# A change to a kernel

A Trainium2 kernel in raw Bass. Each change is traced through the code before it is run; then its result is given, and at the end why.

## The inputs

From the reference program:

~~~python
kernel_name = 'mk_xattn_seq_d1_seqx_r4_661fa9'
~~~

The reference program's inputs, by name, type and shape:

~~~text
x: float32 [32, 256, 256]
ctx_768: float32 [32, 256, 192]
L0_xattn_Wq1: float32 [256, 1024]
L0_xattn_Wk1: float32 [256, 1024]
L0_xattn_Wv1: float32 [256, 1024]
L0_xattn_Wo1: float32 [1024, 256]
L0_xattn_bo1: float32 [256]
L0_xattn_Wq2: float32 [256, 1024]
L0_xattn_Wk2: float32 [192, 1024]
L0_xattn_Wv2: float32 [192, 1024]
L0_xattn_Wo2: float32 [1024, 256]
L0_xattn_bo2: float32 [256]
L0_xattn_Wp: float32 [256, 2048]
L0_xattn_bp: float32 [2048]
L0_xattn_W2: float32 [1024, 256]
L0_xattn_b2: float32 [256]
L0_xattn_g1: float32 [256]
L0_xattn_be1: float32 [256]
L0_xattn_g2: float32 [256]
L0_xattn_be2: float32 [256]
L0_xattn_g3: float32 [256]
L0_xattn_be3: float32 [256]
~~~

## The kernel

This version passes the check below. Parts that the changes do not touch are left out, as marked.

~~~python
from contextlib import ExitStack
import concourse.bass as bass
from concourse import mybir
F32 = mybir.dt.float32
F32R = mybir.dt.float32r
ALU = mybir.AluOpType
ACT = mybir.ActivationFunctionType
AX_X = mybir.AxisListType.X
P = 128
DIM = 256
KT = DIM // P
SEQ = 256
TT = SEQ // P
HEADS = 16
DHEAD = 64
INNER = HEADS * DHEAD
PAIRS = HEADS // 2
CTX = 192
FF = 4 * DIM
EPS = 1e-5
SCALE = DHEAD ** -0.5
HEAD_ROWS = (slice(0, DHEAD), slice(DHEAD, P))
RING = 4
SCORES, EXPS, NORMED, TURNED, LOADED, WEIGHTED, PROJECTED = 1, 2, 3, 4, 6, 6, 8
QUAD = 32
QUADS = P // QUAD
TURN = 2 * TT * TT * QUAD
TURN_CONTEXT, TURN_H = 2, 4
V_COLS = INNER // 4
FIRST, LOOP, LAST, DRAIN = range(4)
def counts(c):
    return not isinstance(c, int) or c > 0
def sequences(nc, eng, n, step):
    for p in range(0, PAIRS, 2):
        step(0, p, FIRST)
    with nc.Fori(1, n - 1, engines=[eng.engine], hint_back_edge=True) as b:
        for p in range(0, PAIRS, 2):
            step(b, p, LOOP)
    for p in range(0, PAIRS, 2):
        step(n - 1, p, LAST)
    for p in range(0, PROJECTED, 2):
        step(n, p, DRAIN)
def alive(part, p, lag):
    return p >= lag if part == FIRST else p < lag if part == DRAIN else True
def make_identity(nc, pool, ident, made):
    pool.memset(ident[:], 0.0).then_inc(made, 1)
    pool.wait_ge(made, 1)
    pool.affine_select(out=ident[:], in_=ident[:], compare_op=ALU.not_equal, fill=1.0, base=0,
                       pattern=[[-1, P]], channel_multiplier=1).then_inc(made, 1)
WEIGHTS = ("wq", "wk", "wv", "wo")
W_COLS = KT * INNER
class AttentionWeights:
    def __init__(self, buffer, loaded, sources, prefetched):
        self.buffer, self.loaded, self.prefetched = buffer, loaded, prefetched
        self.sources = dict(zip(WEIGHTS, sources))
    def raw(self, w):
        i = WEIGHTS.index(w)
        return self.buffer[:, i * W_COLS:(i + 1) * W_COLS]
    def count(self, w):
        return 48 if self.sources[w].shape[0] == CTX else 16
# ... lines 61 to 75 left out
    def load(self, sp):
        sp.dma_start(self.raw_wp, self.wp.rearrange("(k p) n -> p k n", p=P)).then_inc(self.loaded["wp"], 16)
        sp.dma_start(self.raw_w2, self.w2.rearrange("(k p) n -> p k n", p=P)).then_inc(self.loaded["w2"], 16)
def attention(nc, tag, x_in, ctx_in, x_out, weights, bo, gamma, beta, prefetch, yout, y_stored, before):
    n = x_in.shape[0]
    cross = ctx_in is not None
    with ExitStack() as es:
        def sb(name, shape, dt):
            return es.enter_context(nc.sbuf_tensor(tag + name, shape, dt))
        def bank(name, banks=1):
            return es.enter_context(nc.psum_tensor(tag + name, [P, banks * 512], F32))
        def sem(name):
            return es.enter_context(nc.semaphore(tag + name))
# ... lines 89 to 113 left out
            c_t = sb("c_t", [P, KT, SEQ], F32)
            c_hi = sb("c_hi", [P, KT, SEQ], F32R)
# ... lines 116 to 122 left out
        turns = nc.dram_tensor(tag + "turns", [PAIRS, QUADS, QUAD, QUADS, TURN], F32).ap()
# ... lines 124 to 132 left out
        ps_misc = bank("ps_misc")
# ... lines 134 to 154 left out
        c_transposed = sem("c_transposed")
        c_t_ready = sem("c_t_ready")
        c_hi_ready = sem("c_hi_ready")
        c_ready = sem("c_ready")
# ... lines 159 to 162 left out
        v_ready = sem("v_ready")
# ... lines 164 to 169 left out
        turn_stored = [sem("turn_stored0"), sem("turn_stored1")]
        turn_loaded = [sem(f"turn_loaded{i}") for i in range(RING)]
        pv_done = sem("pv_done")
        o_hi_ready = sem("o_hi_ready")
        o_ready = sem("o_ready")
        wo_done = sem("wo_done")
        y_added = sem("y_added")
        def rows(seq):
            return seq.rearrange("(t p) d -> p t d", p=P)
        def stored_count(b, q):
            return 16 * QUADS * (PAIRS // 2 * b + q // 2 + 1)
        block = es.enter_context(nc.Block())
        @block.sync
        def _(sp):
            def load_context(b):
                c = rows(ctx_in[b])
                sp.dma_start(ct[:, :, 0:CTX], c).then_inc(ctx_loaded, 16)
                sp.dma_start(ct[:, :, CTX:DIM], c[:, :, P:CTX]).then_inc(ctx_loaded, 16)
            sp.dma_start(xt[:], rows(x_in[0])).then_inc(x_loaded, 16)
            if cross:
                load_context(0)
            if not weights.prefetched:
                weights.load(sp)
            def load_next(b):
                sp.wait_ge(xnorm_ready, b)
                sp.dma_start(xt[:], rows(x_in[b])).then_inc(x_loaded, 16)
                if cross:
                    sp.wait_ge(c_transposed, b)
                    load_context(b)
            def load_residual(b):
                sp.dma_start(xres[:], rows(x_in[b])).then_inc(residual_loaded, 16)
            def store(b):
                sp.wait_ge(y_added, b + 1)
                sp.dma_start(rows(x_out[b]), yout[:]).then_inc(y_stored, 16)
            def store_turn(b, p):
                s = PAIRS * b + p - TURNED
                slot = (p - TURNED) % PAIRS
                sp.wait_ge(turned, s + 1)
                for i in range(QUADS):
                    sp.dma_start(turns[slot, :, :, i].rearrange("j k n -> k j n"),
                                 blocks[QUAD * i:QUAD * (i + 1), slot % 2].rearrange("k (j n) -> k j n", j=QUADS)
                                 ).then_inc(turn_stored[slot % 2], 16)
            def load_turn(b, p):
                slot = (p - LOADED) % PAIRS
                sp.wait_ge(turn_stored[slot % 2], stored_count(b, p - LOADED))
                sp.dma_start(probs_t[:, slot % RING], turns[slot].rearrange("j k i n -> (j k) (i n)")
                             ).then_inc(turn_loaded[slot % RING], 16)
            def step(b, p, part):
                for pair in (p, p + 1):
                    if alive(part, pair, LOADED):
                        load_turn(b, pair)
                if part in (FIRST, LOOP) and p == 0:
                    load_next(b + 1)
                for pair in (p, p + 1):
                    if alive(part, pair, TURNED):
                        store_turn(b, pair)
                if part == FIRST and p == 2:
                    prefetch(sp)
                if part in (LOOP, LAST) and p == 6:
                    store(b - 1)
                    sp.wait_ge(y_stored, 16 * b)
                    load_residual(b)
            load_residual(0)
            if before is not None:
                sp.wait_ge(before, 16 * n)
            sequences(nc, sp, n, step)
            store(n - 1)
        @block.gpsimd
        def _(pool):
# ... lines 239 to 242 left out
            def norm_power(b):
                pool.wait_ge(meanvar_ready, TT * (b + 1))
                if counts(c := b):
                    pool.wait_ge(xnorm_ready, c)
                pool.tensor_tensor(var_eps[:], meanvar[:, :, 1], eps[:], ALU.add).then_inc(var_ready, 1)
                pool.wait_ge(var_ready, b + 1)
                pool.tensor_tensor(rstd[:], var_eps[:], minus_half[:], ALU.pow).then_inc(rstd_ready, 1)
            def norm_apply(b):
                pool.wait_ge(rstd_ready, b + 1)
                if counts(c := b):
                    pool.wait_ge(h_transposed, c)
                mean = meanvar[:, :, 0:1].to_broadcast([P, TT, DIM])
                pool.tensor_tensor(xnorm[:], xt[:], mean, ALU.subtract).then_inc(centred, 1)
                pool.wait_ge(centred, b + 1)
                pool.tensor_tensor(xnorm[:], xnorm[:], rstd[:].unsqueeze(2).to_broadcast([P, TT, DIM]),
                                   ALU.mult).then_inc(xnorm_ready, 1)
            def low_h(b):
                pool.wait_ge(h_hi_ready, b + 1)
                pool.tensor_tensor(h_lo[:], h_t[:], h_hi[:].bitcast(F32), ALU.subtract).then_inc(h_ready, 1)
            def low_context(b):
                pool.wait_ge(c_hi_ready, b + 1)
                pool.wait_ge(h_ready, b + 1)
                pool.tensor_tensor(c_lo[:], c_t[:, 0], c_hi[:, 0].bitcast(F32), ALU.subtract).then_inc(c_ready, 1)
            def residual(b):
                pool.wait_ge(residual_loaded, 16 * (b + 1))
                bias = bo_row[:].unsqueeze(1).to_broadcast([P, TT, DIM])
                pool.tensor_tensor(xres[:], xres[:], bias, ALU.add).then_inc(xres_ready, 1)
            def normalise(b, p):
                s = PAIRS * b + p - NORMED
                slot = (p - NORMED) % RING
                pool.wait_ge(inv_ready, s + 1)
                scale = row_inv[:, slot].unsqueeze(2).to_broadcast([P, 2 * TT, SEQ])
                tile = probs[:, slot % 2].rearrange("p h t k -> p (h t) k")
                pool.tensor_tensor(tile, tile, scale, ALU.mult).then_inc(probs_ready, 1)
            def step(b, p, part):
                for pair in (p, p + 1):
                    if alive(part, pair, NORMED):
                        normalise(b, pair)
                if part != FIRST and p == 0:
                    residual(b - 1)
                if part in (FIRST, LOOP) and p == 2:
                    norm_power(b + 1)
                    norm_apply(b + 1)
                if part in (FIRST, LOOP) and p == 6:
                    low_h(b + 1)
                    if cross:
                        low_context(b + 1)
            norm_power(0)
            norm_apply(0)
            low_h(0)
            if cross:
                low_context(0)
            pool.wait_ge(h_ready, 1)
            pool.wait_ge(w_hi_ready, 4)
            pool.tensor_tensor(w_lo["wo"][:], weights.raw("wo"), w_hi["wo"][:].bitcast(F32),
                               ALU.subtract).then_inc(wo_ready, 1)
            pool.wait_ge(consts_loaded, 48)
            sequences(nc, pool, n, step)
        @block.scalar
        def _(act):
# ... lines 303 to 306 left out
            def weight_high(w):
                act.wait_ge(weights.loaded[w], weights.count(w))
                act.activation(w_hi[w][:], weights.raw(w), ACT.Copy,
                               scale=SCALE if w == "wq" else 1.0).then_inc(w_hi_ready, 1)
            def exps(s, slot, h):
                act.wait_ge(neg_max_ready, 2 * s + h + 1)
                if counts(c := s - 1):
                    act.wait_ge(turned, c)
                for t in range(TT):
                    i = TT * h + t
                    last = act.activation(probs[:, slot % 2, h, t], scores[:, slot % 2, h, t], ACT.Exp,
                                          bias=neg_max[:, slot % 2, i:i + 1],
                                          accum_out=row_sum[:, slot, i:i + 1])
                last.then_inc(exps_done, 1)
            def scale_shift(b):
                act.wait_ge(h_transposed, b + 1)
                if counts(c := b):
                    act.wait_ge(h_ready, c)
                for k in range(KT):
                    last = act.activation(h_t[:, k], ps_misc[:, k * SEQ:(k + 1) * SEQ], ACT.Identity,
                                          bias=beta_c[:, k:k + 1], scale=gamma_c[:, k:k + 1])
                last.then_inc(h_t_ready, 1)
            def high_h(b):
                act.wait_ge(h_t_ready, b + 1)
                if counts(c := PAIRS * b):
                    act.wait_ge(qk_done, c)
                if counts(c := PAIRS // 2 * b):
                    act.wait_ge(v_done, c)
                act.activation(h_hi[:], h_t[:], ACT.Copy).then_inc(h_hi_ready, 1)
            def high_context(b):
                act.wait_ge(c_t_ready, b + 1)
                if counts(c := PAIRS * b):
                    act.wait_ge(qk_done, c)
                if counts(c := PAIRS // 2 * b):
                    act.wait_ge(v_done, c)
                act.activation(c_hi[:], c_t[:], ACT.Copy).then_inc(c_hi_ready, 1)
            def copy_v(b, p):
                quarter = p // 2
                act.wait_ge(v_done, PAIRS // 2 * b + quarter + 1)
                if counts(c := PAIRS * (b - 1) + p + 2):
                    act.wait_ge(pv_done, c)
                act.activation(v[:, :, quarter * V_COLS:(quarter + 1) * V_COLS],
                               ps_misc[:].rearrange("p (t n) -> p t n", n=V_COLS), ACT.Copy).then_inc(v_ready, 1)
            def high_o(b, p):
                act.wait_ge(pv_done, PAIRS * b + p - PROJECTED + 2)
                act.activation(o_hi[:].rearrange("p s q -> p (s q)"), ps_o[:], ACT.Copy).then_inc(o_hi_ready, 1)
            def high_parts(g, p):
                act.wait_ge(qk_done, g + 1)
                if counts(c := g - 1):
                    act.wait_ge(scores_done, c)
                act.activation(qk_hi[:, p % 2], ps_qk[:], ACT.Copy).then_inc(qk_hi_ready, 1)
            def step(b, p, part):
                g = PAIRS * b + p
                if alive(part, p, PROJECTED):
                    high_o(b, p)
                if part != DRAIN:
                    high_parts(g, p)
                if alive(part, p, EXPS):
                    for h in range(2):
                        exps(g - EXPS, (p - EXPS) % RING, h)
                if part != DRAIN:
                    copy_v(b, p)
                    if part in (FIRST, LOOP) and p == TURN_H:
                        scale_shift(b + 1)
                    if part in (FIRST, LOOP) and p == 6:
                        high_h(b + 1)
                        if cross:
                            high_context(b + 1)
                    high_parts(g + 1, p + 1)
                if alive(part, p + 1, EXPS):
                    for h in range(2):
                        exps(g + 1 - EXPS, (p + 1 - EXPS) % RING, h)
            weight_high("wq")
            weight_high("wk")
            act.wait_ge(consts_loaded, 48)
            scale_shift(0)
            high_h(0)
            if cross:
                high_context(0)
            weight_high("wv")
            weight_high("wo")
            sequences(nc, act, n, step)
        @block.vector
        def _(dve):
            def norm_stats(b):
                dve.wait_ge(x_loaded, 16 * (b + 1))
                for t in range(TT):
                    nc.vector.bn_stats(stats[:, t], xt[:, t]).then_inc(stats_ready, 1)
                dve.wait_ge(stats_ready, TT * (b + 1))
                nc.vector.memset(pause[:], 0.0)
                for t in range(TT):
                    nc.vector.bn_aggr(meanvar[:, t], stats[:, t]).then_inc(meanvar_ready, 1)
            def context_copy(b):
                dve.wait_ge(c_transposed, b + 1)
                nc.vector.tensor_copy(c_t[:].rearrange("p k q -> p (k q)"), ps_misc[:]).then_inc(c_t_ready, 1)
            def output(b):
                dve.wait_ge(wo_done, PAIRS * (b + 1))
                dve.wait_ge(xres_ready, b + 1)
                nc.vector.tensor_tensor(yout[:].rearrange("p t d -> p (t d)"), ps_y[:],
                                        xres[:].rearrange("p t d -> p (t d)"), ALU.add).then_inc(y_added, 1)
            def low_context(b):
                dve.wait_ge(c_hi_ready, b + 1)
                nc.vector.tensor_tensor(c_hi[64:P, 1], c_t[64:P, 1], c_hi[64:P, 1].bitcast(F32),
                                        ALU.subtract).then_inc(c_ready, 1)
            def maxima(s, slot, h):
                r = slice(TT * h, TT * h + TT)
                dve.wait_ge(scores_done, s + 1)
                nc.vector.tensor_reduce(neg_max[:, slot, r], scores[:, slot, h], AX_X, ALU.max,
                                        negate=True).then_inc(neg_max_ready, 1)
            def low_parts(g, p):
                slot = p % 2
                dve.wait_ge(qk_hi_ready, g + 1)
                if counts(c := g - 1):
                    dve.wait_ge(scores_done, c)
                nc.vector.tensor_tensor(qk_lo[:, slot], ps_qk[:], qk_hi[:, slot].bitcast(F32),
                                        ALU.subtract).then_inc(qk_ready, 1)
            def turn(b, p):
                s = PAIRS * b + p - TURNED
                slot = (p - TURNED) % 2
                dve.wait_ge(probs_ready, s + 1)
                if counts(c := stored_count(b, p - TURNED - 2)):
                    dve.wait_ge(turn_stored[slot], c)
                nc.vector.transpose(blocks[:, slot].rearrange("p (j a q) -> p a j q", j=QUADS, q=QUAD),
                                    probs[:, slot].rearrange("p h t (k j q) -> p (h t k) j q", j=QUADS, q=QUAD)
                                    ).then_inc(turned, 1)
            def inverse(b, p):
                s = PAIRS * b + p - NORMED
                slot = (p - NORMED) % RING
                dve.wait_ge(exps_done, 2 * s + 2)
                nc.vector.reciprocal(row_inv[:, slot], row_sum[:, slot]).then_inc(inv_ready, 1)
            def low_o(b, p):
                dve.wait_ge(o_hi_ready, PAIRS // 2 * b + (p - PROJECTED) // 2 + 1)
                nc.vector.tensor_tensor(o_lo[:].rearrange("p s q -> p (s q)"), ps_o[:],
                                        o_hi[:].rearrange("p s q -> p (s q)").bitcast(F32),
                                        ALU.subtract).then_inc(o_ready, 1)
            def step(b, p, part):
                g = PAIRS * b + p
                if alive(part, p, NORMED):
                    inverse(b, p)
                if alive(part, p, PROJECTED):
                    low_o(b, p)
                if alive(part, p, TURNED):
                    turn(b, p)
                if part != DRAIN:
                    low_parts(g, p)
                if part != FIRST and p == 6:
                    output(b - 1)
                if alive(part, p + 1, TURNED):
                    turn(b, p + 1)
                if alive(part, p + 1, NORMED):
                    inverse(b, p + 1)
                if part in (FIRST, LOOP) and p == 2:
                    norm_stats(b + 1)
                if alive(part, p, SCORES):
                    maxima(g - SCORES, (p - SCORES) % 2, 0)
                if part != DRAIN:
                    low_parts(g + 1, p + 1)
                if part in (FIRST, LOOP) and p == TURN_CONTEXT and cross:
                    context_copy(b + 1)
                if alive(part, p, SCORES):
                    maxima(g - SCORES, (p - SCORES) % 2, 1)
                if part in (FIRST, LOOP) and p == 6 and cross:
                    low_context(b + 1)
                if alive(part, p + 1, SCORES):
                    for h in range(2):
                        maxima(g + 1 - SCORES, (p + 1 - SCORES) % 2, h)
            norm_stats(0)
            if cross:
                context_copy(0)
            for i, w in enumerate(("wq", "wk", "wv")):
                if w == "wv" and cross:
                    low_context(0)
                dve.wait_ge(w_hi_ready, i + 1)
                if w == "wq":
                    nc.vector.scalar_tensor_tensor(w_lo[w][:], weights.raw(w), SCALE, w_hi[w][:].bitcast(F32),
                                                   ALU.mult, ALU.subtract).then_inc(w_ready, 1)
                else:
                    nc.vector.tensor_tensor(w_lo[w][:], weights.raw(w), w_hi[w][:].bitcast(F32),
                                            ALU.subtract).then_inc(w_ready, 1)
            sequences(nc, dve, n, step)
        @block.tensor
        def _(pe):
# ... lines 489 to 509 left out
            def project_v(b, p, part):
                quarter = p // 2
                if counts(c := PAIRS // 2 * b + quarter):
                    pe.wait_ge(v_ready, c)
                if cross and part in (FIRST, LOOP) and p == TURN_CONTEXT + 2:
                    pe.wait_ge(c_t_ready, b + 2)
                if part in (FIRST, LOOP) and p == TURN_H + 2:
                    pe.wait_ge(h_t_ready, b + 2)
                if part == FIRST and p == 0:
                    pe.wait_ge(w_ready, 3)
                passes = list(terms(not cross, "wv"))
                for t in range(TT):
                    for j, (a, m) in enumerate(passes):
                        last = nc.tensor.matmul(ps_misc[:, t * V_COLS:(t + 1) * V_COLS], a[:, t * P:(t + 1) * P],
                                                m[:, quarter * V_COLS:(quarter + 1) * V_COLS],
                                                start=j == 0, stop=j == len(passes) - 1)
                last.then_inc(v_done, 1)
# ... lines 527 to 532 left out
            def transpose_h(b):
                pe.wait_ge(xnorm_ready, b + 1)
                if counts(c := PAIRS // 2 * b - 1):
                    pe.wait_ge(v_ready, c)
                if cross:
                    pe.wait_ge(c_t_ready, b + 1)
                transposes(xnorm, h_transposed)
            def transpose_context(b):
                pe.wait_ge(ctx_loaded, 32 * (b + 1))
                if counts(c := PAIRS // 2 * b - 2):
                    pe.wait_ge(v_ready, c)
                transposes(ct, c_transposed)
            def project_qk(b, p):
                pe.wait_ge(h_hi_ready, b + 1)
                if counts(c := PAIRS * b + p):
                    pe.wait_ge(qk_ready, c)
                project_pair(ps_qk[:, 0:SEQ], p, True, "wq", b + 1 if p == 0 else None)
                if cross:
                    pe.wait_ge(c_ready, 2 * (b + 1))
                project_pair(ps_qk[:, SEQ:2 * SEQ], p, not cross, "wk").then_inc(qk_done, 1)
            def score(b, p):
                s = PAIRS * b + p - SCORES
                slot = (p - SCORES) % 2
                pe.wait_ge(qk_ready, s + 1)
                if counts(c := 2 * (s - 1)):
                    pe.wait_ge(exps_done, c)
                passes = ((qk_hi, qk_hi), (qk_lo, qk_hi), (qk_hi, qk_lo))
                for i, (q, k) in enumerate(passes):
                    for t in range(TT):
                        for h in range(2):
                            rows = HEAD_ROWS[h]
                            last = nc.tensor.matmul(scores[:, slot, h, t], q[rows, slot, t * P:(t + 1) * P],
                                                    k[rows, slot, SEQ:2 * SEQ], start=i == 0 and t == 0,
                                                    stop=i == len(passes) - 1 and t == TT - 1,
                                                    skip_group_check=True)
                last.then_inc(scores_done, 1)
            def weigh(b, p):
                q = (p - WEIGHTED) % PAIRS
                seq = b if p >= WEIGHTED else b - 1
                pe.wait_ge(v_ready, PAIRS // 2 * seq + q // 2 + 1)
                if counts(c := PAIRS // 2 * b + (p - WEIGHTED) // 2):
                    pe.wait_ge(o_ready, c)
                slot = (p - WEIGHTED) % RING
                pe.wait_ge(turn_loaded[slot], 16 * (PAIRS // RING * b + (p - WEIGHTED) // RING + 1))
                turned_t = probs_t[:, slot].rearrange("p (i h t k q) -> p h k t i q", h=2, t=TT, k=TT, q=QUAD)
                half = q % 2
                for k in range(TT):
                    for h in range(2):
                        c = (2 * q + h) * DHEAD
                        last = nc.tensor.matmul(
                            ps_o[DHEAD * h:DHEAD * (h + 1), half * SEQ:(half + 1) * SEQ],
                            v[:, k, c:c + DHEAD], turned_t[:, h, k], start=k == 0 and half == 0,
                            stop=k == TT - 1 and half == 1, skip_group_check=True)
                last.then_inc(pv_done, 1)
            def project_out(b, p):
                q = p % PAIRS
                if q == 0:
                    pe.wait_ge(wo_ready, 1)
                pe.wait_ge(o_ready, PAIRS // 2 * b + (p - PROJECTED) // 2 + 1)
                for t in range(TT):
                    for i, (a, m) in enumerate(((o_hi, wo_hi), (o_lo, wo_hi), (o_hi, wo_lo))):
                        last = nc.tensor.matmul(ps_y[:, t * DIM:(t + 1) * DIM], a[:, q % 2, t * P:(t + 1) * P],
                                                m[:, q], start=q == 0 and t == 0 and i == 0,
                                                stop=q == PAIRS - 1 and t == TT - 1 and i == 2,
                                                skip_group_check=True)
                last.then_inc(wo_done, 1)
            def step(b, p, part):
                if part != DRAIN:
                    project_qk(b, p)
                    project_v(b, p, part)
                for pair in (p, p + 1):
                    if alive(part, pair, PROJECTED):
                        project_out(b, pair)
                if part != DRAIN:
                    project_qk(b, p + 1)
                if part in (FIRST, LOOP) and p == TURN_CONTEXT and cross:
                    transpose_context(b + 1)
                if part in (FIRST, LOOP) and p == TURN_H:
                    transpose_h(b + 1)
                for pair in (p, p + 1):
                    if alive(part, pair, SCORES):
                        score(b, pair)
                for pair in (p, p + 1):
                    if alive(part, pair, WEIGHTED):
                        weigh(b, pair)
            pe.wait_ge(ident_made, 2)
            if cross:
                transpose_context(0)
            transpose_h(0)
            pe.wait_ge(w_ready, 2)
            sequences(nc, pe, n, step)
GROUP = 2
GT = GROUP * TT
GTOK = GROUP * SEQ
HT = FF // P
WP_PARTS = (slice(FF, FF + 512), slice(0, 512), slice(FF + 512, 2 * FF), slice(512, FF))
DOWN = 2
def feed_forward(nc, tag, x_in, x_out, weights, bp, b2, gamma, beta, before):
    n = x_in.shape[0] // GROUP
    with ExitStack() as es:
        def sb(name, shape, dt):
            return es.enter_context(nc.sbuf_tensor(tag + name, shape, dt))
        def bank(name, banks=1):
            return es.enter_context(nc.psum_tensor(tag + name, [P, banks * 512], F32))
        def sem(name):
            return es.enter_context(nc.semaphore(tag + name))
# ... lines 639 to 674 left out
        y_stored = sem("y_stored")
# ... lines 676 to 695 left out
        def rows(group):
            return group.rearrange("(t p) d -> p t d", p=P)
        def groups(eng, step):
            for j in range(HT):
                step(0, 0, j, FIRST)
# ... lines 701 to 711 left out
        def _(sp):
            def load(b, parity):
# ... lines 714 to 716 left out
                sp.dma_start(xt[:, parity], rows(x_in[b])).then_inc(x_loaded[parity], 16)
            def store(b):
                sp.wait_ge(y_added, 2 * (b + 1))
                sp.dma_start(rows(x_out[b]), yout[:]).then_inc(y_stored, 16)
            load(0, 0)
            sp.wait_ge(before, 16 * GROUP * n)
# ... lines 723 to 731 left out
            for b in range(n - 3, n):
                store(b)
            sp.wait_ge(y_stored, 16 * n)
        @block.gpsimd
        def _(pool):
# ... lines 737 to 739 left out
            def norm_power(b):
                pool.wait_ge(var_ready, b + 1)
                if counts(c := b):
                    pool.wait_ge(xnorm_ready, c)
                pool.tensor_tensor(rstd[:], var_eps[:], minus_half[:], ALU.pow).then_inc(rstd_ready, 1)
            def residual(b, parity):
                pool.wait_ge(x_loaded[parity], 8 * (b - parity) + 16)
                if counts(c := 2 * b):
                    pool.wait_ge(y_added, c)
                if counts(c := 16 * b):
                    pool.wait_ge(y_stored, c)
                bias = b2_row[:].unsqueeze(1).to_broadcast([P, GT, DIM])
                pool.tensor_tensor(xres[:], xt[:, parity], bias, ALU.add).then_inc(xres_ready, 1)
# ... lines 753 to 762 left out
        def _(act):
# ... lines 764 to 769 left out
            for cols in WP_PARTS:
                act.activation(wp_hi[:, :, cols], weights.raw_wp[:, :, cols], ACT.Copy).then_inc(w_hi_ready, 1)
            act.wait_ge(weights.loaded["w2"], 16)
            act.activation(w2_hi[:], weights.raw_w2, ACT.Copy).then_inc(w_hi_ready, 1)
            act.wait_ge(consts_loaded, 64)
            def step(b, parity, j, part):
                if part == DRAIN:
                    return
                i = HT * b + j
                slot = j % 2
                act.wait_ge(gate_done, i + 1)
                if counts(c := i - 1):
                    act.wait_ge(gated_ready, c)
                act.activation(gelu[:, slot], ps_gate[slot][:], ACT.Gelu,
                               bias=bp_c[:, HT + j:HT + j + 1]).then_inc(gelu_ready, 1)
                act.wait_ge(gated_ready, i + 1)
                if counts(c := i - 1):
                    act.wait_ge(down_done, c)
                act.activation(u_hi[:, slot], gated[:, slot], ACT.Copy).then_inc(u_hi_ready, 1)
            groups(act, step)
        @block.vector
        def _(dve):
            def norm_stats(b, parity):
                dve.wait_ge(x_loaded[parity], 8 * (b - parity) + 16)
                for t in range(GT):
                    nc.vector.bn_stats(stats[:, t], xt[:, parity, t]).then_inc(stats_ready, 1)
                dve.wait_ge(stats_ready, GT * (b + 1))
                nc.vector.memset(pause[:], 0.0)
                for t in range(GT):
                    nc.vector.bn_aggr(meanvar[:, t], stats[:, t]).then_inc(meanvar_ready, 1)
                dve.wait_ge(meanvar_ready, GT * (b + 1))
                nc.vector.tensor_scalar(var_eps[:], meanvar[:, :, 1], EPS, None, ALU.add).then_inc(var_ready, 1)
            def norm_apply(b, parity):
                dve.wait_ge(rstd_ready, b + 1)
                if counts(c := b):
                    dve.wait_ge(h_transposed, c)
                for t in range(GT):
                    last = nc.vector.tensor_scalar(xnorm[:, t], xt[:, parity, t], meanvar[:, t, 0:1], rstd[:, t:t + 1],
                                                   ALU.subtract, ALU.mult)
                last.then_inc(xnorm_ready, 1)
            def scale_shift(b):
                dve.wait_ge(h_transposed, b + 1)
                for k in range(KT):
                    last = nc.vector.tensor_scalar(h_t[:, k], ps_ht[:, k * GTOK:(k + 1) * GTOK], gamma_c[:, k:k + 1],
                                                   beta_c[:, k:k + 1], ALU.mult, ALU.add)
                last.then_inc(h_t_ready, 1)
            def split_h(b, parity):
                dve.wait_ge(h_t_ready, b + 1)
                if counts(c := HT * (b - 1)):
                    dve.wait_ge(a_done, c)
                nc.vector.tensor_copy(h_hi[:, parity], h_t[:]).then_inc(h_hi_ready, 1)
                dve.wait_ge(h_hi_ready, b + 1)
                nc.vector.tensor_tensor(h_lo[:, parity], h_t[:], h_hi[:, parity].bitcast(F32),
                                        ALU.subtract).then_inc(h_ready, 1)
            norm_stats(0, 0)
            norm_apply(0, 0)
            for i, cols in enumerate(WP_PARTS):
# ... lines 827 to 831 left out
                nc.vector.tensor_tensor(wp_lo[:, :, cols], weights.raw_wp[:, :, cols], wp_hi[:, :, cols].bitcast(F32),
                                        ALU.subtract).then_inc(w_ready, 1)
            dve.wait_ge(w_hi_ready, len(WP_PARTS) + 1)
            nc.vector.tensor_tensor(w2_lo[:], weights.raw_w2, w2_hi[:].bitcast(F32), ALU.subtract).then_inc(w_ready, 1)
            def step(b, parity, j, part):
                i = HT * b + j
                slot = j % 2
                if part != DRAIN:
                    dve.wait_ge(a_done, i + 1)
                    dve.wait_ge(gelu_ready, i + 1)
                    if counts(c := i - 1):
                        dve.wait_ge(u_ready, c)
                    nc.vector.scalar_tensor_tensor(gated[:, slot], ps_a[slot][:], bp_c[:, j:j + 1], gelu[:, slot],
                                                   ALU.add, ALU.mult).then_inc(gated_ready, 1)
                if j == DOWN - 1 and part != FIRST:
                    dve.wait_ge(down_done, HT * b)
                    dve.wait_ge(xres_ready, b)
                    for half in range(2):
                        r = slice(half * TT, (half + 1) * TT)
                        nc.vector.tensor_tensor(yout[:, r].rearrange("p t d -> p (t d)"),
                                                ps_y[:, half * 512:(half + 1) * 512],
                                                xres[:, r].rearrange("p t d -> p (t d)"),
                                                ALU.add).then_inc(y_added, 1)
                if part != DRAIN:
                    dve.wait_ge(u_hi_ready, i + 1)
                    if counts(c := i - 1):
                        dve.wait_ge(down_done, c)
                    nc.vector.tensor_tensor(u_lo[:, slot], gated[:, slot], u_hi[:, slot].bitcast(F32),
                                            ALU.subtract).then_inc(u_ready, 1)
                if part in (FIRST, LOOP):
                    if j == 2:
                        norm_stats(b + 1, 1 - parity)
                    if j == 3:
                        norm_apply(b + 1, 1 - parity)
                    if j == 5:
                        scale_shift(b + 1)
                    if j == 6:
                        split_h(b + 1, 1 - parity)
            groups(dve, step)
        @block.tensor
        def _(pe):
            def transpose_h(b):
                pe.wait_ge(xnorm_ready, b + 1)
                if counts(c := b):
                    pe.wait_ge(h_t_ready, c)
                for k in range(KT):
                    for t in range(GT):
                        last = nc.tensor.transpose(ps_ht[:, k * GTOK + t * P:k * GTOK + (t + 1) * P],
                                                   xnorm[:, t, k * P:(k + 1) * P], ident[:])
                last.then_inc(h_transposed, 1)
            def up(out, column, parity, done):
# ... lines 883 to 885 left out
                last.then_inc(done, 1)
            def step(b, parity, j, part):
                i = HT * b + j
                slot = j % 2
                if part != DRAIN:
                    pe.wait_ge(h_ready, b + 1)
                    if part == FIRST and j % 4 == 0:
                        pe.wait_ge(w_ready, 2 * (j // 4 + 1))
                    if counts(c := i - 1):
                        pe.wait_ge(gelu_ready, c)
                    up(ps_gate[slot][:], FF + j * P, parity, gate_done)
                    if counts(c := i - 1):
                        pe.wait_ge(gated_ready, c)
                    up(ps_a[slot][:], j * P, parity, a_done)
                if alive(part, j, DOWN):
                    q = (j - DOWN) % HT
                    pe.wait_ge(u_ready, i - DOWN + 1)
                    if part == FIRST and q == 0:
                        pe.wait_ge(w_ready, len(WP_PARTS) + 1)
                    if q == 0:
                        if counts(c := 2 * b):
                            pe.wait_ge(y_added, c)
                    for t in range(GT):
                        for s, (a, m) in enumerate(((u_hi, w2_hi), (u_lo, w2_hi), (u_hi, w2_lo))):
                            last = nc.tensor.matmul(ps_y[:, t * DIM:(t + 1) * DIM], a[:, q % 2, t * P:(t + 1) * P],
                                                    m[:, q], start=q == 0 and t % 2 == 0 and s == 0,
                                                    stop=q == HT - 1 and t % 2 == 1 and s == 2,
                                                    skip_group_check=True)
                    last.then_inc(down_done, 1)
                if part in (FIRST, LOOP) and j == 4:
                    transpose_h(b + 1)
# ... lines 917 to 919 left out
_W = "L0_xattn_"
_INS = ["x", "ctx_768"] + [_W + w for w in (
    "Wq1", "Wk1", "Wv1", "Wo1", "bo1", "Wq2", "Wk2", "Wv2", "Wo2", "bo2", "Wp", "bp", "W2", "b2",
    "g1", "be1", "g2", "be2", "g3", "be3")]
def block_program(nc, a, out):
    x1 = nc.dram_tensor("after_self_attention", a["x"].shape, F32).ap()
    x2 = nc.dram_tensor("after_cross_attention", a["x"].shape, F32).ap()
    w = {k[len(_W):]: v for k, v in a.items() if k.startswith(_W)}
    with ExitStack() as es:
        raw = [es.enter_context(nc.sbuf_tensor(f"raw{i}", [P, len(WEIGHTS) * W_COLS], F32)) for i in range(2)]
        def loaded(tag, names):
            return {k: es.enter_context(nc.semaphore(f"{tag}loaded_{k}")) for k in names}
# ... lines 932 to 934 left out
        yout = [es.enter_context(nc.sbuf_tensor(f"yout{i}", [P, TT, DIM], F32)) for i in range(2)]
        stored = [es.enter_context(nc.semaphore(tag + "y_stored")) for tag in ("self_", "cross_")]
# ... lines 937 to 941 left out
def kernel(**inputs):
# ... lines 943 to 947 left out
    for name in _INS:
        arrays["in_" + name] = np.ascontiguousarray(inputs[name])
        aps[name] = nc.dram_tensor("in_" + name, arrays["in_" + name].shape, F32, kind="ExternalInput").ap()
    out = nc.dram_tensor("out", arrays["in_x"].shape, F32, kind="ExternalOutput").ap()
# ... lines 952 to 955 left out
~~~

## The check

Each version is built for the chip and then run in the instruction-level simulator with its race detector on. The run must end, and the outputs must be finite and agree with the reference within bounds. A version can fail by a data race, a semaphore race, a deadlock, NaN or inf, wrong values, a read of memory that it has not written, or a refusal by the build. The simulator fills memory that was never written with NaN and refuses most reads of bytes that still belong to an earlier tile.

## Change 1, to the kernel above

~~~diff
--- before.py
+++ after.py
@@ -21,7 +21,7 @@
 SCALE = DHEAD ** -0.5
 HEAD_ROWS = (slice(0, DHEAD), slice(DHEAD, P))
 RING = 4
-SCORES, EXPS, NORMED, TURNED, LOADED, WEIGHTED, PROJECTED = 1, 2, 3, 4, 6, 6, 8
+SCORES, EXPS, NORMED, TURNED_EVEN, TURNED_ODD, LOADED, WEIGHTED, PROJECTED, SUMMED = 2, 2, 2, 2, 4, 6, 8, 8, 16
 QUAD = 32
 QUADS = P // QUAD
 TURN = 2 * TT * TT * QUAD
@@ -31,15 +31,17 @@
 def counts(c):
     return not isinstance(c, int) or c > 0
 def sequences(nc, eng, n, step):
-    for p in range(0, PAIRS, 2):
-        step(0, p, FIRST)
-    with nc.Fori(1, n - 1, engines=[eng.engine], hint_back_edge=True) as b:
+    for b in range(2):
+        for p in range(0, PAIRS, 2):
+            step(b, p, FIRST)
+    with nc.Fori(2, n - 1, engines=[eng.engine], hint_back_edge=True) as b:
         for p in range(0, PAIRS, 2):
             step(b, p, LOOP)
     for p in range(0, PAIRS, 2):
         step(n - 1, p, LAST)
     for p in range(0, PROJECTED, 2):
         step(n, p, DRAIN)
+    step(n + 1, 0, DRAIN)
 def alive(part, p, lag):
     return p >= lag if part == FIRST else p < lag if part == DRAIN else True
 def make_identity(nc, pool, ident, made):
@@ -176,6 +178,10 @@
         y_added = sem("y_added")
         def rows(seq):
             return seq.rearrange("(t p) d -> p t d", p=P)
+        def live(part, b, p, lag):
+            if part == FIRST:
+                return PAIRS * b + p >= lag
+            return PAIRS * (b - n) + p < lag if part == DRAIN else True
         def stored_count(b, q):
             return 16 * QUADS * (PAIRS // 2 * b + q // 2 + 1)
         block = es.enter_context(nc.Block())
@@ -201,34 +207,37 @@
             def store(b):
                 sp.wait_ge(y_added, b + 1)
                 sp.dma_start(rows(x_out[b]), yout[:]).then_inc(y_stored, 16)
-            def store_turn(b, p):
-                s = PAIRS * b + p - TURNED
-                slot = (p - TURNED) % PAIRS
+            def store_turn(b, p, lag):
+                s = PAIRS * b + p - lag
+                slot = (p - lag) % PAIRS
                 sp.wait_ge(turned, s + 1)
                 for i in range(QUADS):
                     sp.dma_start(turns[slot, :, :, i].rearrange("j k n -> k j n"),
                                  blocks[QUAD * i:QUAD * (i + 1), slot % 2].rearrange("k (j n) -> k j n", j=QUADS)
                                  ).then_inc(turn_stored[slot % 2], 16)
-            def load_turn(b, p):
+            def load_turn(b, p, part):
                 slot = (p - LOADED) % PAIRS
+                if part == DRAIN:
+                    sp.wait_ge(pv_done, PAIRS * b + p - LOADED - RING + 1)
                 sp.wait_ge(turn_stored[slot % 2], stored_count(b, p - LOADED))
                 sp.dma_start(probs_t[:, slot % RING], turns[slot].rearrange("j k i n -> (j k) (i n)")
                              ).then_inc(turn_loaded[slot % RING], 16)
             def step(b, p, part):
                 for pair in (p, p + 1):
-                    if alive(part, pair, LOADED):
-                        load_turn(b, pair)
+                    if live(part, b, pair, LOADED):
+                        load_turn(b, pair, part)
                 if part in (FIRST, LOOP) and p == 0:
                     load_next(b + 1)
-                for pair in (p, p + 1):
-                    if alive(part, pair, TURNED):
-                        store_turn(b, pair)
-                if part == FIRST and p == 2:
+                if p == 2 and live(part, b, p, SUMMED):
+                    store(b - 2)
+                    sp.wait_ge(y_stored, 16 * (b - 1))
+                    load_residual(b - 1)
+                if live(part, b, p + 1, TURNED_ODD):
+                    store_turn(b, p + 1, TURNED_ODD)
+                if live(part, b, p, TURNED_EVEN):
+                    store_turn(b, p, TURNED_EVEN)
+                if part == FIRST and b == 0 and p == 2:
                     prefetch(sp)
-                if part in (LOOP, LAST) and p == 6:
-                    store(b - 1)
-                    sp.wait_ge(y_stored, 16 * b)
-                    load_residual(b)
             load_residual(0)
             if before is not None:
                 sp.wait_ge(before, 16 * n)
@@ -263,6 +272,10 @@
                 pool.wait_ge(c_hi_ready, b + 1)
                 pool.wait_ge(h_ready, b + 1)
                 pool.tensor_tensor(c_lo[:], c_t[:, 0], c_hi[:, 0].bitcast(F32), ALU.subtract).then_inc(c_ready, 1)
+                pool.wait_ge(c_ready, 2 * b + 1)
+                pool.tensor_tensor(c_hi[64:P, 1], c_t[64:P, 1], c_hi[64:P, 1].bitcast(F32),
+                                   ALU.subtract).then_inc(c_ready, 1)
+                pool.wait_ge(c_ready, 2 * b + 2)
             def residual(b):
                 pool.wait_ge(residual_loaded, 16 * (b + 1))
                 bias = bo_row[:].unsqueeze(1).to_broadcast([P, TT, DIM])
@@ -275,18 +288,18 @@
                 tile = probs[:, slot % 2].rearrange("p h t k -> p (h t) k")
                 pool.tensor_tensor(tile, tile, scale, ALU.mult).then_inc(probs_ready, 1)
             def step(b, p, part):
-                for pair in (p, p + 1):
-                    if alive(part, pair, NORMED):
-                        normalise(b, pair)
-                if part != FIRST and p == 0:
-                    residual(b - 1)
-                if part in (FIRST, LOOP) and p == 2:
+                if part != DRAIN and p == 0 and counts(b):
+                    low_h(b)
+                    if cross:
+                        low_context(b)
+                if part in (FIRST, LOOP) and p == 4:
                     norm_power(b + 1)
                     norm_apply(b + 1)
-                if part in (FIRST, LOOP) and p == 6:
-                    low_h(b + 1)
-                    if cross:
-                        low_context(b + 1)
+                if p == 6 and live(part, b, p, PROJECTED):
+                    residual(b - 1)
+                for pair in (p, p + 1):
+                    if live(part, b, pair, NORMED):
+                        normalise(b, pair)
             norm_power(0)
             norm_apply(0)
             low_h(0)
@@ -326,6 +339,9 @@
                     last = act.activation(h_t[:, k], ps_misc[:, k * SEQ:(k + 1) * SEQ], ACT.Identity,
                                           bias=beta_c[:, k:k + 1], scale=gamma_c[:, k:k + 1])
                 last.then_inc(h_t_ready, 1)
+            def context_copy(b):
+                act.wait_ge(c_transposed, b + 1)
+                act.activation(c_t[:].rearrange("p k q -> p (k q)"), ps_misc[:], ACT.Copy).then_inc(c_t_ready, 1)
             def high_h(b):
                 act.wait_ge(h_t_ready, b + 1)
                 if counts(c := PAIRS * b):
@@ -357,25 +373,29 @@
                 act.activation(qk_hi[:, p % 2], ps_qk[:], ACT.Copy).then_inc(qk_hi_ready, 1)
             def step(b, p, part):
                 g = PAIRS * b + p
-                if alive(part, p, PROJECTED):
+                even, odd = (p - EXPS) % RING, (p + 1 - EXPS) % RING
+                if part != DRAIN and p == 0 and counts(b):
+                    high_h(b)
+                    if cross:
+                        high_context(b)
+                if part in (FIRST, LOOP) and p == TURN_CONTEXT + 2 and cross:
+                    context_copy(b + 1)
+                if part in (FIRST, LOOP) and p == TURN_H + 2:
+                    scale_shift(b + 1)
+                if live(part, b, p, EXPS):
+                    for h in range(2):
+                        exps(g - EXPS, even, h)
+                if live(part, b, p, PROJECTED):
                     high_o(b, p)
+                if live(part, b, p + 1, EXPS):
+                    exps(g + 1 - EXPS, odd, 0)
                 if part != DRAIN:
                     high_parts(g, p)
-                if alive(part, p, EXPS):
-                    for h in range(2):
-                        exps(g - EXPS, (p - EXPS) % RING, h)
+                if live(part, b, p + 1, EXPS):
+                    exps(g + 1 - EXPS, odd, 1)
                 if part != DRAIN:
                     copy_v(b, p)
-                    if part in (FIRST, LOOP) and p == TURN_H:
-                        scale_shift(b + 1)
-                    if part in (FIRST, LOOP) and p == 6:
-                        high_h(b + 1)
-                        if cross:
-                            high_context(b + 1)
                     high_parts(g + 1, p + 1)
-                if alive(part, p + 1, EXPS):
-                    for h in range(2):
-                        exps(g + 1 - EXPS, (p + 1 - EXPS) % RING, h)
             weight_high("wq")
             weight_high("wk")
             act.wait_ge(consts_loaded, 48)
@@ -404,10 +424,6 @@
                 dve.wait_ge(xres_ready, b + 1)
                 nc.vector.tensor_tensor(yout[:].rearrange("p t d -> p (t d)"), ps_y[:],
                                         xres[:].rearrange("p t d -> p (t d)"), ALU.add).then_inc(y_added, 1)
-            def low_context(b):
-                dve.wait_ge(c_hi_ready, b + 1)
-                nc.vector.tensor_tensor(c_hi[64:P, 1], c_t[64:P, 1], c_hi[64:P, 1].bitcast(F32),
-                                        ALU.subtract).then_inc(c_ready, 1)
             def maxima(s, slot, h):
                 r = slice(TT * h, TT * h + TT)
                 dve.wait_ge(scores_done, s + 1)
@@ -420,11 +436,11 @@
                     dve.wait_ge(scores_done, c)
                 nc.vector.tensor_tensor(qk_lo[:, slot], ps_qk[:], qk_hi[:, slot].bitcast(F32),
                                         ALU.subtract).then_inc(qk_ready, 1)
-            def turn(b, p):
-                s = PAIRS * b + p - TURNED
-                slot = (p - TURNED) % 2
+            def turn(b, p, lag):
+                s = PAIRS * b + p - lag
+                slot = (p - lag) % 2
                 dve.wait_ge(probs_ready, s + 1)
-                if counts(c := stored_count(b, p - TURNED - 2)):
+                if counts(c := stored_count(b, p - lag - 2)):
                     dve.wait_ge(turn_stored[slot], c)
                 nc.vector.transpose(blocks[:, slot].rearrange("p (j a q) -> p a j q", j=QUADS, q=QUAD),
                                     probs[:, slot].rearrange("p h t (k j q) -> p (h t k) j q", j=QUADS, q=QUAD)
@@ -441,41 +457,33 @@
                                         ALU.subtract).then_inc(o_ready, 1)
             def step(b, p, part):
                 g = PAIRS * b + p
-                if alive(part, p, NORMED):
+                if live(part, b, p, SCORES):
+                    for h in range(2):
+                        maxima(g - SCORES, 0, h)
+                if live(part, b, p + 1, TURNED_ODD):
+                    turn(b, p + 1, TURNED_ODD)
+                if live(part, b, p, SCORES):
+                    maxima(g + 1 - SCORES, 1, 0)
                     inverse(b, p)
-                if alive(part, p, PROJECTED):
+                    maxima(g + 1 - SCORES, 1, 1)
+                if p == 0 and live(part, b, p, SUMMED):
+                    output(b - 2)
+                if live(part, b, p, PROJECTED):
                     low_o(b, p)
-                if alive(part, p, TURNED):
-                    turn(b, p)
                 if part != DRAIN:
                     low_parts(g, p)
-                if part != FIRST and p == 6:
-                    output(b - 1)
-                if alive(part, p + 1, TURNED):
-                    turn(b, p + 1)
-                if alive(part, p + 1, NORMED):
+                if live(part, b, p, SCORES):
                     inverse(b, p + 1)
+                if live(part, b, p, TURNED_EVEN):
+                    turn(b, p, TURNED_EVEN)
                 if part in (FIRST, LOOP) and p == 2:
                     norm_stats(b + 1)
-                if alive(part, p, SCORES):
-                    maxima(g - SCORES, (p - SCORES) % 2, 0)
                 if part != DRAIN:
                     low_parts(g + 1, p + 1)
-                if part in (FIRST, LOOP) and p == TURN_CONTEXT and cross:
-                    context_copy(b + 1)
-                if alive(part, p, SCORES):
-                    maxima(g - SCORES, (p - SCORES) % 2, 1)
-                if part in (FIRST, LOOP) and p == 6 and cross:
-                    low_context(b + 1)
-                if alive(part, p + 1, SCORES):
-                    for h in range(2):
-                        maxima(g + 1 - SCORES, (p + 1 - SCORES) % 2, h)
             norm_stats(0)
             if cross:
                 context_copy(0)
             for i, w in enumerate(("wq", "wk", "wv")):
-                if w == "wv" and cross:
-                    low_context(0)
                 dve.wait_ge(w_hi_ready, i + 1)
                 if w == "wq":
                     nc.vector.scalar_tensor_tensor(w_lo[w][:], weights.raw(w), SCALE, w_hi[w][:].bitcast(F32),
@@ -568,10 +576,7 @@
                 last.then_inc(scores_done, 1)
             def weigh(b, p):
                 q = (p - WEIGHTED) % PAIRS
-                seq = b if p >= WEIGHTED else b - 1
-                pe.wait_ge(v_ready, PAIRS // 2 * seq + q // 2 + 1)
-                if counts(c := PAIRS // 2 * b + (p - WEIGHTED) // 2):
-                    pe.wait_ge(o_ready, c)
+                pe.wait_ge(v_ready, PAIRS // 2 * (b - 1) + q // 2 + 1)
                 slot = (p - WEIGHTED) % RING
                 pe.wait_ge(turn_loaded[slot], 16 * (PAIRS // RING * b + (p - WEIGHTED) // RING + 1))
                 turned_t = probs_t[:, slot].rearrange("p (i h t k q) -> p h k t i q", h=2, t=TT, k=TT, q=QUAD)
@@ -597,24 +602,25 @@
                                                 skip_group_check=True)
                 last.then_inc(wo_done, 1)
             def step(b, p, part):
+                for pair in (p, p + 1):
+                    if live(part, b, pair, SCORES):
+                        score(b, pair)
+                for pair in (p, p + 1):
+                    if live(part, b, pair, WEIGHTED):
+                        weigh(b, pair)
                 if part != DRAIN:
                     project_qk(b, p)
                     project_v(b, p, part)
-                for pair in (p, p + 1):
-                    if alive(part, pair, PROJECTED):
-                        project_out(b, pair)
+                if live(part, b, p, PROJECTED):
+                    project_out(b, p)
                 if part != DRAIN:
                     project_qk(b, p + 1)
                 if part in (FIRST, LOOP) and p == TURN_CONTEXT and cross:
                     transpose_context(b + 1)
                 if part in (FIRST, LOOP) and p == TURN_H:
                     transpose_h(b + 1)
-                for pair in (p, p + 1):
-                    if alive(part, pair, SCORES):
-                        score(b, pair)
-                for pair in (p, p + 1):
-                    if alive(part, pair, WEIGHTED):
-                        weigh(b, pair)
+                if live(part, b, p + 1, PROJECTED):
+                    project_out(b, p + 1)
             pe.wait_ge(ident_made, 2)
             if cross:
                 transpose_context(0)
~~~

### Trace

1. The diff, hunk by hunk.
- Lags become SCORES, EXPS, NORMED, TURNED_EVEN 2, TURNED_ODD 4, LOADED 6, WEIGHTED and PROJECTED 8, SUMMED 16.
- `sequences`: two FIRST rounds, a loop from 2, an extra `step(n + 1, 0, DRAIN)`.
- A new `live` counts across sequences.
- SP: turn stores are split odd then even; a drain-only `pv_done` wait is added; output store and residual load move to p == 2.
- Pool: takes the second half of `low_context` (c_hi); low_h moves to p == 0, norm to p == 4, residual to p == 6.
- ACT: takes `context_copy`; high_h and high_context move to p == 0; the odd exps are split.
- DVE: reordered; `low_context` removed.
- PE: score and weigh come first; `weigh` drops its `o_ready` wait and uses b - 1 for v.

2. Are all pairs covered once? Score FIRST begins at g = 2, s = 0, and drains at (n,0) for 8n-2 and 8n-1. Odd turns begin at p = 4 with s = 5-4 = 1 and drain at p = 0 (8n-3) and p = 2 (8n-1). Even turns begin at p = 2 with s = 0 and end at (n,0) with 8n-2. DVE and SP both use odd p-3, then even p-2, so `turned` counts in pair order. At (n+1,0) only `output(n-1)` is live (8 < 16); lag 8 gives 8 < 8, false. Every pair is covered once.

3. Can the early waits be wrong? For s = 0, `stored_count(0, -2)` = 64·(-1+1) = 0, skipped. For s = 1 the argument is -1, also 0. In `weigh` at (1,0), q = 0 waits v_ready 1, and turn_loaded[0] 16·(2-2+1) = 16, the first load. These values are right.

4. Does `load_turn` overwrite probs_t before `weigh` has read it? The load of s = p-6 replaces s-4 = p-10, weighed at PE step p-2; the pair load replaces p-9, same step. No `pv_done` wait exists in LOOP. SP at step p-2 waited `turned` for pair p-4. DVE issues that even turn after `low_o(b, p)` of the same step, which waits o_hi_ready, which follows ACT's pv_done wait for both weighs. DVE queues are strict FIFO, so the chain covers both. In the drain p = 4 has no preceding even turn; there the added wait is 8n+4-9 = 8n-5, exactly weigh 8n-6 finished. The pair asks 8n-4, met at drain step 2, whose inputs were loaded at step 0. No cycle.

5. At SP step p, the even store p-4 is already issued before load p-6 waits on the same `turn_stored[0]`. Could its increments stand in for those of p-6? DVE `turn` of p-4 waits `stored_count(b, p - lag - 2)`, namely all of p-6, before `turned`; SP needs that `turned` to issue the p-4 store. The threshold was therefore already reached by p-6 alone. For odd pairs p-5 is the newest store issued. The DRAM slot s % 8: store s follows weigh s-8 through low_o in the same or the previous step, so the old load is over.

6. The removed `o_ready` wait: what protects ps_o from the next weigh? PE's previous step ended with `project_out(b, p + 1)`, which waited o_ready for that quarter, after ACT high_o and DVE low_o had read ps_o. For o_hi, high_o waits pv_done of weighs that follow the older project_out on PE; the PSUM page of the Trainium skill says matmuls complete in program order. That removal is covered.

7. ps_y: project_out q = 0 of sequence b-1 starts at (b,0) while `output(b-2)` must read the bank. Its o_ready comes from low_o, which DVE issues after output in the same step. The output itself waits wo_done 8(b-1), reached at (b-1,6). xres: residual(b-2) at pool (b-1,6) waits 16(b-1), loads 0 to b-2, the last issued at SP (b-1,2). For b = 2 that is load 0 from the prologue. At (b,2), store(b-2) waits y_added b-1 before load_residual(b-1) replaces xres, and y_stored 16(b-1) precedes that load, protecting yout. Drain: store(n-2) at (n,2), residual(n-1) at (n,6), output at (n+1,0), final store. Nothing is missing.

8. Cross context. DVE keeps its own `context_copy` for sequence 0; ACT defines another. Context 1: PE transposes at (0,2), ACT copies at the start of (0,4), PE project_v(0,4) waits c_t_ready 2. Could the ACT copy overwrite c_t while Pool still subtracts? PE waited c_ready 2(b+1) before issuing that transpose, and ACT waits c_transposed. Pool's new write uses SBUF only, and c_ready rises 2b+1 then 2b+2 in one engine with waits between. c_hi is rewritten only after qk_done 8b and v_done 4b. The removed DVE call for sequence 0 is replaced by Pool's prologue call.

9. h_t: scale_shift(b+1) at (b,6) waits h_ready b+1, issued by Pool at (b,0), and h_transposed from PE at (b,4). PE's transpose_h needs v_ready 4b+3, from ACT copy_v(b,4). PE project_v(b,6) waits h_t_ready b+2 from the head of ACT step 6. Pool norm at p = 4 needs DVE statistics from p = 2 and x loaded from p = 0. Every producer is earlier.

10. Is there a wait cycle within a step? PE scores p-2 and p-1; score p-1 needs exps p-3, ACT step p-2. DVE makes the even maxima, ACT does the even exps, PE weighs, ACT high_o. DVE's odd turn p-3 needs normalise from Pool step p-2. The odd h = 0 maximum comes next, releasing ACT's odd exps; their `turned` wait is p-2, met by that odd turn. DVE inverse(p-2) needs even exps, already issued. low_o follows high_o; high_parts(g) then feeds low_parts(g), which releases PE project_qk(p+1). The odd inverse needs h = 1 exps, whose maximum came earlier. The even turn needs Pool normalise p-2, whose inverse is done. The step drains, also at p = 0, where ACT and Pool first do h and context from finished inputs.

11. Score slots: score s waits exps_done 2(s-1), so scores and neg_max slots are free; high_parts waits scores_done g-1. row_inv of s-4 is turned before reuse. probs of s-2 is turned by exps' own wait. copy_v(b,p) waits pv_done 8(b-1)+p+2, issued at the head of that PE step.

12. `project_pair`, `terms`, `transposes` and `prefetch` internals are partly unseen; no verdict rests on them. The riskiest new access is the LOOP reload of probs_t without a pv_done wait, closed by `low_o(b, p)` standing before `turn(b, p, TURNED_EVEN)`. No fault survives, so the forecast is a pass.

Verdict before the run: it passes the check (chance of passing: 84 in 100).

### Result

The version passed the check.

## Why change 1 passed

A near version failed with a data race:

~~~text
RaceCondition: Single-core race (core 0)
WRITE(self_probs_t) without proper synchronization with prior op READ(self_probs_t) which is PE instruction #10309, but this WRITE is only synchronized with PE instructions through #10296. The current op is SDMA packets on HWDGE queue of SP (qSPDynamicHW) engines 0,1,2,3,4,5,6,7,8,9,10,11,12,13,14,15 (#1385 on engine 0).
[cut]
~~~

From that version to this one:

~~~diff
--- before.py
+++ after.py
@@ -216,6 +216,8 @@
                                  blocks[QUAD * i:QUAD * (i + 1), slot % 2].rearrange("k (j n) -> k j n", j=QUADS)
                                  ).then_inc(turn_stored[slot % 2], 16)
-            def load_turn(b, p):
+            def load_turn(b, p, part):
                 slot = (p - LOADED) % PAIRS
+                if part == DRAIN:
+                    sp.wait_ge(pv_done, PAIRS * b + p - LOADED - RING + 1)
                 sp.wait_ge(turn_stored[slot % 2], stored_count(b, p - LOADED))
                 sp.dma_start(probs_t[:, slot % RING], turns[slot].rearrange("j k i n -> (j k) (i n)")
@@ -224,5 +226,5 @@
                 for pair in (p, p + 1):
                     if live(part, b, pair, LOADED):
-                        load_turn(b, pair)
+                        load_turn(b, pair, part)
                 if part in (FIRST, LOOP) and p == 0:
                     load_next(b + 1)
@@ -271,6 +273,8 @@
                 pool.wait_ge(h_ready, b + 1)
                 pool.tensor_tensor(c_lo[:], c_t[:, 0], c_hi[:, 0].bitcast(F32), ALU.subtract).then_inc(c_ready, 1)
+                pool.wait_ge(c_ready, 2 * b + 1)
                 pool.tensor_tensor(c_hi[64:P, 1], c_t[64:P, 1], c_hi[64:P, 1].bitcast(F32),
                                    ALU.subtract).then_inc(c_ready, 1)
+                pool.wait_ge(c_ready, 2 * b + 2)
             def residual(b):
                 pool.wait_ge(residual_loaded, 16 * (b + 1))
~~~

The easiest place to break is the reuse of `probs_t`, four slots deep, by the last turned loads. In the loop, the load of pair p-6 at step p replaces pair p-10, which PE weighs at step p-2. SP has already waited on `turned` for the even pair p-4, which DVE turns at step p-2, after that step's own `low_o`. That `low_o` waits on `o_hi_ready`, which ACT increments only after its `pv_done` wait for both weighs of the step.

In the drain the chain ends. The last even turn is pair 8n-2 at (n,0). At (n,2) only the odd turn of 8n-1 is left, and it stands before that step's `low_o`. The loads at (n,4), pairs 8n-2 and 8n-1, replace 8n-6 and 8n-5, weighed at (n,2). The line that keeps this right is `sp.wait_ge(pv_done, PAIRS * b + p - LOADED - RING + 1)`, asking 8n-5 and 8n-4.

The near version has no such wait. Its message is a WRITE of `self_probs_t` by SP, ordered with PE only through #10296, against a READ by PE #10309. The message does not name the pair. Of the lines that differ, only the drain's `pv_done` wait orders a write of `probs_t`, so the racing load is a drain reload, and by the chain above one of those at (n,4). The two added `c_ready` waits stand in `low_context`, which does not touch `probs_t`. The rule, that a reload must be ordered after the last read, comes from the message; the order itself is traced in the code.

The trace in hindsight. The forecast was right. Step 4 decided it. It found that LOOP has no `pv_done` wait, followed the `low_o` chain that replaces it, and saw that drain p = 4 "has no preceding even turn". Its counts hold on recount: 8n+4-9 = 8n-5, and 8n-4 for the second load of the step. The counts of steps 2, 3, 7, 9 and 11 also agree with the code. Step 12 says no verdict rests on the partly unseen helpers. The pass settles, for the simulator, the dropped `o_ready` wait of step 6 and the `c_hi` write moved to Pool in step 8. It settles nothing about the chip.

To carry over. When a pipeline's lags change and a buffer reload is ordered only through another engine's later work, check in the drain steps whether that work still runs before each last reload, and whether a direct wait on the readers' semaphore replaces it there.
